# Bidirectional decay mixing, top-half token routing and a GELU feed-forward layer

A Trainium2 kernel in Tile, and a series of changes to it. Each change is traced through the code, then its result is given.

For each batch the kernel mixes tokens with forward and backward decay scans on VectorE, gates the result, stores it to `yscr`, ranks the tokens, and sends the upper half through a two-layer GELU network on TensorE with operands split into two F16 parts. Batch 0 goes through `first_tile`, eight column tiles driven by `first_cond` inside `with tc.manual_schedule():`, where every engine gets its work in the order of the code. Later batches run through `cond_steps` and `topk_steps`, one step at a time between the matmul slots of the batch before. Weight statistics come from generators of eight chunks each, and weights are converted in batch 0 and read back from DRAM scratch afterwards. Tiles of one tag share that tag's slots, a slot is freed when all accesses of its tile are done, and generated semaphores order the engines.

## The inputs

The reference program's inputs, by name, type and shape:

~~~text
x: float32 [4, 1024, 1024]
fside_BxSxS_0: float32 [4, 1024, 1024]
cond_512: float32 [4, 256]
L0_cond_w: float32 [1024]
L0_cond_u: float32 [1024]
L0_ffn_w_r: float32 [1024]
L0_ffn_b_r: float32 []
L0_ffn_w1: float32 [1024, 4096]
L0_ffn_b1: float32 [4096]
L0_ffn_w2: float32 [4096, 1024]
L0_ffn_b2: float32 [1024]
~~~

## The kernel

This version passes the check below.

~~~python
from contextlib import ExitStack
from itertools import chain
import numpy as np
import concourse.bass as bass
import concourse.tile as tile
from concourse import bass_isa, mybir
from concourse.masks import make_identity
from concourse._compat import with_exitstack
F32 = mybir.dt.float32
F16 = mybir.dt.float16
BF16 = mybir.dt.bfloat16
I32 = mybir.dt.int32
AF = mybir.ActivationFunctionType
ALU = mybir.AluOpType
AX = mybir.AxisListType
PSUM = bass.MemoryType.PSUM
DRAM = bass.MemoryType.DRAM
B, T, C, F, TD = 4, 1024, 1024, 4096, 256
K = T // 2
P = 128
NT = T // P
NC = C // P
NF = F // P
NS = K // P
G = 2
FG = NF // G
E30 = float(np.exp(np.float32(30.0)))
@with_exitstack
def adaln_ffn(ctx, tc, x, f, cond, cw, cu, w_r, b_r, w1, b1, w2, b2, out):
    nc = tc.nc
    V, A, PE, PL, SP = nc.vector, nc.scalar, nc.tensor, nc.gpsimd, nc.sync
    const = ctx.enter_context(tc.tile_pool(name="const", bufs=1))
    sm = ctx.enter_context(tc.tile_pool(name="sm", bufs=2))
    dram = ctx.enter_context(tc.tile_pool(name="dram", bufs=1, space=DRAM))
    wpool = ctx.enter_context(tc.tile_pool(name="wpool", bufs=4))
    rawp = ctx.enter_context(tc.tile_pool(name="rawp", bufs=3))
    first = ExitStack()
    pp1 = first.enter_context(tc.tile_pool(name="pp1", bufs=1))
    pp2 = first.enter_context(tc.tile_pool(name="pp2", bufs=2))
    pq = first.enter_context(tc.tile_pool(name="pq", bufs=1, space=PSUM))
    x_rows = x.rearrange("b t c -> (b t) c")
    out_rows = out.rearrange("b t c -> (b t) c")
    yscr = [dram.tile([T, C], F32, name=f"yscr{b}") for b in range(B)]
    w1s = [dram.tile([P, 4096], F16, name=f"w1s{i}") for i in range(16)]
    w2s = [dram.tile([P, 4096], F16, name=f"w2s{i}") for i in range(16)]
    ident = const.tile([P, P], F32, name="ident")
    make_identity(nc, ident)
    ones = const.tile([P, P], F32, name="ones")
    PL.memset(ones, 1.0)
    iota = const.tile([P, K], F16, name="iota")
    PL.iota(iota, pattern=[[1, K]], base=0, channel_multiplier=0, allow_small_or_imprecise_dtypes=True)
    tok = const.tile([P, NT], F16, name="tok")
    PL.iota(tok, pattern=[[P, NT]], base=0, channel_multiplier=1, allow_small_or_imprecise_dtypes=True)
    above = const.tile([P, P], F32, name="above")
    PL.affine_select(above, ones, pattern=[[1, P]], compare_op=ALU.is_gt, fill=0.0, base=0, channel_multiplier=-1)
    one = const.tile([P, 1], F16, name="one")
    PL.memset(one, 1.0)
    ngd = const.tile([P, 2], F32, name="ngd")
    PL.memset(ngd[:, 0:1], -1e-8)
    PL.memset(ngd[:, 1:2], 1e-8)
    junk_a = const.tile([P, T], BF16, name="junk_a")
    junk_v = const.tile([P, T], BF16, name="junk_v")
    cols = const.tile([P, NF + 2 * NC], F32, name="cols")
    b1c = cols[:, 0:NF]
    wc = cols[:, NF : NF + NC]
    uc = cols[:, NF + NC : NF + 2 * NC]
    small = pp1.tile([NF + 2 * NC, P], F32, name="small")
    cnd = pp1.tile([P, B, TD], F32, name="cnd")
    wr_b = const.tile([P, C], F32, name="wr_b")
    b2_b = const.tile([P, C], F32, name="b2_b")
    br_b = const.tile([P, 1], F32, name="br_b")
    def small_inputs():
        A.dma_start(out=small[0:NF, :], in_=b1.rearrange("(a p) -> a p", p=P))
        A.dma_start(out=small[NF : NF + NC, :], in_=cw.rearrange("(a p) -> a p", p=P))
        A.dma_start(out=small[NF + NC : NF + 2 * NC, :], in_=cu.rearrange("(a p) -> a p", p=P))
        A.dma_start(out=cnd, in_=cond.rearrange("(o b) t -> o b t", o=1).to_broadcast([P, B, TD]))
        A.dma_start(out=wr_b, in_=w_r.rearrange("(o c) -> o c", o=1).to_broadcast([P, C]))
        A.dma_start(out=b2_b, in_=b2.rearrange("(o c) -> o c", o=1).to_broadcast([P, C]))
        A.dma_start(out=br_b, in_=b_r.rearrange("(o c) -> o c", o=1).to_broadcast([P, 1]))
        psm = pq.tile([P, NF + 2 * NC], F32, name="psm", tag="num")
        PE.transpose(psm, small, ident[0 : NF + 2 * NC, 0 : NF + 2 * NC])
        V.tensor_copy(cols, psm)
    def step(gen):
        return next(gen, "end") if gen is not None else "end"
    def pow2_scale(dst, src, name):
        t = sm.tile([P, 1], I32, name=f"pw_t{name}", tag="pw_t")
        e = sm.tile([P, 2], I32, name=f"pw_e{name}", tag="pw_e")
        V.tensor_scalar(t, src.bitcast(I32), 23, None, ALU.logical_shift_right)
        V.tensor_scalar(t, t, 1, None, ALU.add)
        V.tensor_scalar(t, t, 1, None, ALU.logical_shift_right)
        V.tensor_scalar(e[:, 0:1], t, -1, 205, ALU.mult, ALU.add)
        V.tensor_scalar(e[:, 1:2], t, 49, None, ALU.add)
        V.tensor_scalar(dst.bitcast(I32), e, 23, None, ALU.logical_shift_left)
    def sum_all(dst, src, pool=None, tag="pm"):
        r = sm.tile([P, 1], F32, name="sa_r")
        V.tensor_reduce(r, src, AX.X, ALU.add)
        ps = (pool or pm).tile([P, 1], F32, name="sa_ps", tag=tag)
        PE.matmul(ps, ones, r, start=True, stop=True)
        V.tensor_copy(dst, ps)
    dec = const.tile([P, B, NC], F32, name="dec")
    ngc = const.tile([P, B], F32, name="ngc")
    b1n = const.tile([P, 1], F32, name="b1n")
    def decays():
        csum = const.tile([P, B], F32, name="csum")
        V.tensor_reduce(csum, cnd, AX.X, ALU.add)
        tf = const.tile([P, B], F32, name="tf")
        A.activation(tf, csum, AF.Tanh, scale=0.5)
        V.tensor_scalar(tf, tf, 0.5, 0.5, ALU.mult, ALU.add)
        dsc = const.tile([P, B], F32, name="dsc")
        V.tensor_scalar(dsc, tf, 0.5, 0.5, ALU.mult, ALU.add)
        V.tensor_scalar(ngc, tf, -0.1, -0.4, ALU.mult, ALU.add)
        dw = const.tile([P, NC], F32, name="dw")
        A.activation(dw, wc, AF.Exp)
        A.activation(dw, dw, AF.Exp, scale=-1.0)
        for b in range(B):
            V.tensor_scalar(dec[:, b, :], dw, dsc[:, b : b + 1], None, ALU.mult)
        b1s = sm.tile([P, 1], F32, name="b1s", bufs=1)
        A.activation(junk_a[:, 0:NF], b1c, AF.Square, accum_out=b1s)
        sum_all(b1n, b1s, pq, "num")
    w1r = w1.rearrange("(kc p) (i c) -> i p kc c", p=P, c=2 * P)
    w2r = w2.rearrange("(i a p) (h c) -> h i p a c", p=P, a=4, h=2)
    frob = [[const.tile([P, 1], F32, name=f"frob{k}{g}") for g in range(G)] for k in range(2)]
    wsc = [[const.tile([P, 2], F32, name=f"wsc{k}{g}") for g in range(G)] for k in range(2)]
    NCH = 16 // G
    def wload(k, i, name):
        raw = rawp.tile([P, 2048], F32, name=f"{name}{k}_{i}", tag="raw")
        if k == 0:
            SP.dma_start(out=raw.rearrange("p (a c) -> p a c", a=8), in_=w1r[i])
        else:
            SP.dma_start(out=raw.rearrange("p (a c) -> p a c", a=4), in_=w2r[i % 2, i // 2])
        return raw
    def weight_stats(k, g, pool=None, tag="pm"):
        st = const.tile([P, NCH], F32, name=f"st{k}{g}")
        raws = [wload(k, g * NCH, "raws")]
        for i in range(NCH):
            yield
            if i + 1 < NCH:
                raws.append(wload(k, g * NCH + i + 1, "raws"))
            A.activation(raws[i], raws[i], AF.Square, accum_out=st[:, i : i + 1])
        yield
        sum_all(frob[k][g], st, pool, tag)
        pow2_scale(wsc[k][g], frob[k][g], f"w{k}{g}")
    state = [dict() for _ in range(B)]
    def cond_tile(b, ct):
        st = state[b]
        if ct == 0:
            st["scp"] = sm.tile([P, NT, NC], F32, name="scp")
            st["sqp"] = sm.tile([P, NC], F32, name="sqp")
        cs = slice(ct * P, (ct + 1) * P)
        d = dec[:, b, ct : ct + 1]
        db_ = d.to_broadcast([P, T])
        v = {}
        def load():
            v["fk"] = cp2.tile([P, NT, P], F32, name="fk", tag="fk")
            SP.dma_start(out=v["fk"], in_=f[b].rearrange("(n p) c -> p n c", p=P)[:, :, cs])
            v["xs"] = cp2.tile([P, NT, P], F32, name="xs", bufs=3)
            SP.dma_start(out=v["xs"], in_=x[b].rearrange("(n p) c -> p n c", p=P)[:, :, cs])
        def s0():
            v["kps"] = kps = pc.tile([P, T], F32, name="kps", tag="pc")
            for n in range(NT):
                PE.transpose(kps[:, n * P : (n + 1) * P], v["fk"][:, n, :], ident)
            v["ek"] = cp1.tile([P, T], F32, name="ek")
            A.activation(v["ek"], kps, AF.Exp)
            v["eu"] = cp1.tile([P, T], F32, name="eu")
            A.activation(v["eu"], kps, AF.Exp, bias=uc[:, ct : ct + 1])
        def s1():
            v["ekv"] = cp1.tile([P, T], F32, name="ekv")
            V.scalar_tensor_tensor(v["ekv"], v["ek"], E30, v["kps"], ALU.min, ALU.mult)
            v["euv"] = cp1.tile([P, T], F32, name="euv")
            V.scalar_tensor_tensor(v["euv"], v["eu"], E30, v["kps"], ALU.min, ALU.mult)
            V.tensor_scalar(v["ek"], v["ek"], E30, None, ALU.min)
            SP.dma_start(out=out[b].rearrange("(n p) c -> p n c", p=P)[:, :, cs], in_=v["xs"])
        def scan2(fw, bw, src):
            v[fw] = cp1.tile([P, T], F32, name=fw)
            V.tensor_tensor_scan(v[fw], db_, v[src], 0.0, ALU.mult, ALU.add)
            v[bw] = cp1.tile([P, T + 1], F32, name=bw)
            PL.memset(v[bw][:, T : T + 1], 0.0)
            V.tensor_tensor_scan(v[bw][:, 0:T][:, ::-1], db_, v[src][:, ::-1], 0.0, ALU.mult, ALU.add)
        def s2():
            scan2("df", "bb", "ek")
        def s3():
            scan2("nf", "nb", "ekv")
        def s4():
            df = v["df"]
            V.scalar_tensor_tensor(df, v["bb"][:, 1 : T + 1], d, df, ALU.mult, ALU.add)
            V.scalar_tensor_tensor(df, v["eu"], E30, df, ALU.min, ALU.add)
            V.tensor_scalar(df, df, 1e-8, None, ALU.max)
            v["r0"] = r0 = cp1.tile([P, T], F32, name="r0")
            A.preload_act_table_set("natural_log_exp_and_others")
            A.activation(r0, df, AF.Ln)
            A.activation(r0, r0, AF.Exp, scale=-1.0)
        def s4b():
            nf = v["nf"]
            V.scalar_tensor_tensor(nf, v["nb"][:, 1 : T + 1], d, nf, ALU.mult, ALU.add)
            V.tensor_tensor(nf, nf, v["euv"], ALU.add)
        def s5():
            df, nf, r0 = v["df"], v["nf"], v["r0"]
            V.tensor_tensor(df, df, r0, ALU.mult)
            V.scalar_tensor_tensor(nf, nf, ngc[:, b : b + 1], r0, ALU.mult, ALU.mult)
            V.scalar_tensor_tensor(nf, df, 2.0, nf, ALU.subtract, ALU.mult)
        def s6():
            v["qps"] = qps = pc.tile([P, NT, P], F32, name="qps", tag="pc")
            for n in range(NT):
                PE.transpose(qps[:, n, :], v["nf"][:, n * P : (n + 1) * P], ident)
            v["y"] = cp1.tile([P, NT, P], F32, name="y")
            A.activation(v["y"], v["xs"], AF.Tanh, scale=0.5)
        def s7():
            y = v["y"]
            V.scalar_tensor_tensor(y, y, 1.0, v["qps"], ALU.add, ALU.mult)
            for n in range(NT):
                V.scalar_tensor_tensor(
                    junk_v[:, n * P : (n + 1) * P], y[:, n, :], 1.0, wr_b[:, cs], ALU.mult, ALU.mult,
                    accum_out=st["scp"][:, n, ct : ct + 1],
                )
            A.activation(junk_a[:, 0:T], y.rearrange("p n c -> p (n c)"), AF.Square, accum_out=st["sqp"][:, ct : ct + 1])
        def s8():
            SP.dma_start(out=yscr[b].rearrange("(n p) c -> p n c", p=P)[:, :, cs], in_=v["y"])
        v.update(load=load, s0=s0, s1=s1, s2=s2, s3=s3, s4=s4, s4b=s4b, s5=s5, s6=s6, s7=s7, s8=s8)
        return v
    def cond_steps(b):
        tiles = [cond_tile(b, ct) for ct in range(NC)]
        tiles[0]["load"]()
        tiles[0]["s0"]()
        for i in range(NC + 1):
            t = tiles[i] if i < NC else None
            p = tiles[i - 1] if i else None
            if t:
                if i + 1 < NC:
                    tiles[i + 1]["load"]()
                t["s1"]()
                yield
            if p:
                p["s6"]()
            if t:
                t["s2"]()
                yield
                t["s4"]()
                yield
                t["s3"]()
                yield
            if p:
                p["s7"]()
            if t:
                t["s4b"]()
            yield
            if p:
                p["s8"]()
            if t:
                if i + 1 < NC:
                    tiles[i + 1]["s0"]()
                t["s5"]()
                yield
    def first_tile(ct):
        b = 0
        st = state[0]
        cs = slice(ct * P, (ct + 1) * P)
        d = dec[:, 0, ct : ct + 1]
        db_ = d.to_broadcast([P, T])
        v = {}
        def load():
            v["fk"] = pp2.tile([P, NT, P], F32, name="fk0")
            SP.dma_start(out=v["fk"], in_=f[b].rearrange("(n p) c -> p n c", p=P)[:, :, cs])
            v["xs"] = pp2.tile([P, NT, P], F32, name="xs0", bufs=3)
            SP.dma_start(out=v["xs"], in_=x[b].rearrange("(n p) c -> p n c", p=P)[:, :, cs])
        def s0():
            v["kps"] = kps = pq.tile([P, T], F32, name="kps0")
            for n in range(NT):
                PE.transpose(kps[:, n * P : (n + 1) * P], v["fk"][:, n, :], ident)
            v["ek"] = pp2.tile([P, T], F32, name="ek0")
            A.activation(v["ek"], kps, AF.Exp)
            v["eu"] = pp2.tile([P, T], F32, name="eu0")
            A.activation(v["eu"], kps, AF.Exp, bias=uc[:, ct : ct + 1])
            PL.tensor_scalar(v["ek"], v["ek"], E30, None, ALU.min)
            PL.tensor_scalar(v["eu"], v["eu"], E30, None, ALU.min)
            v["y"] = pp2.tile([P, NT, P], F32, name="y0", bufs=3)
            A.activation(v["y"], v["xs"], AF.Tanh, scale=0.5)
        def scan2(fw, bw, src):
            v[fw] = pp2.tile([P, T], F32, name=fw + "0")
            V.tensor_tensor_scan(v[fw], db_, v[src], 0.0, ALU.mult, ALU.add)
            v[bw] = pp2.tile([P, T + 1], F32, name=bw + "0")
            PL.memset(v[bw][:, T : T + 1], 0.0)
            V.tensor_tensor_scan(v[bw][:, 0:T][:, ::-1], db_, v[src][:, ::-1], 0.0, ALU.mult, ALU.add)
        def sums(name, fw, bw, last):
            v[name] = ps = pq.tile([P, NT, P], F32, name=name, bufs=2 if name == "den" else 1)
            for n in range(NT):
                sl = slice(n * P, (n + 1) * P)
                PE.matmul(ps[:, n, :], v[fw][:, sl], ident, start=True, stop=False)
                PE.matmul(ps[:, n, :], v[bw][:, n * P + 1 : (n + 1) * P + 1], v["dg"], start=False, stop=False)
                PE.matmul(ps[:, n, :], v[last][:, sl], ident, start=False, stop=True)
        def s1():
            v["ekv"] = pp1.tile([P, T], F32, name="ekv0")
            V.tensor_tensor(v["ekv"], v["ek"], v["kps"], ALU.mult)
            v["euv"] = pp2.tile([P, T], F32, name="euv0")
            V.tensor_tensor(v["euv"], v["eu"], v["kps"], ALU.mult)
            SP.dma_start(out=out[b].rearrange("(n p) c -> p n c", p=P)[:, :, cs], in_=v["xs"])
        def s2():
            v["dg"] = dg = pp2.tile([P, P], F32, name="dg0")
            PL.tensor_scalar(dg, ident, d, None, ALU.mult)
            scan2("df", "bb", "ek")
            scan2("nf", "nb", "ekv")
            sums("den", "df", "bb", "eu")
            sums("num", "nf", "nb", "euv")
        def s3():
            v["r0"] = r0 = pp1.tile([P, NT, P], F32, name="r00")
            A.preload_act_table_set("natural_log_exp_and_others")
            A.activation(r0, v["den"], AF.Relu, bias=ngd[:, 0:1])
            A.activation(r0, r0, AF.Ln, bias=ngd[:, 1:2])
            A.activation(r0, r0, AF.Exp, scale=-1.0)
        def s4():
            r0, y = v["r0"], v["y"]
            v["e"] = e = pp1.tile([P, NT, P], F32, name="e0")
            V.scalar_tensor_tensor(e, v["den"], 1e-8, r0, ALU.max, ALU.mult)
            V.scalar_tensor_tensor(r0, v["num"], ngc[:, b : b + 1], r0, ALU.mult, ALU.mult)
            V.scalar_tensor_tensor(e, e, 2.0, r0, ALU.subtract, ALU.mult)
            V.scalar_tensor_tensor(y, y, 1.0, e, ALU.add, ALU.mult)
            SP.dma_start(out=yscr[b].rearrange("(n p) c -> p n c", p=P)[:, :, cs], in_=y)
            for n in range(NT):
                V.scalar_tensor_tensor(
                    junk_v[:, n * P : (n + 1) * P], y[:, n, :], 1.0, wr_b[:, cs], ALU.mult, ALU.mult,
                    accum_out=st["scp"][:, n, ct : ct + 1],
                )
            A.activation(junk_a[:, 0:T], y.rearrange("p n c -> p (n c)"), AF.Square, accum_out=st["sqp"][:, ct : ct + 1])
        v.update(load=load, s0=s0, s1=s1, s2=s2, s3=s3, s4=s4)
        return v
    def first_cond(extra):
        st = state[0]
        st["scp"] = sm.tile([P, NT, NC], F32, name="scp")
        st["sqp"] = sm.tile([P, NC], F32, name="sqp")
        tiles = [first_tile(ct) for ct in range(NC)]
        tiles[0]["load"]()
        small_inputs()
        tiles[1]["load"]()
        tiles[0]["s0"]()
        decays()
        step(extra)
        for i in range(NC):
            if i + 2 < NC:
                tiles[i + 2]["load"]()
            tiles[i]["s1"]()
            if i:
                tiles[i - 1]["s3"]()
            if i + 1 < NC:
                tiles[i + 1]["s0"]()
            step(extra)
            tiles[i]["s2"]()
            if i:
                tiles[i - 1]["s4"]()
        step(extra)
        tiles[-1]["s3"]()
        tiles[-1]["s4"]()
    def topk_steps(b):
        st = state[b]
        sc = sm.tile([P, NT], F32, name="sc")
        V.tensor_reduce(sc, st["scp"], AX.X, ALU.add)
        V.tensor_scalar(sc, sc, br_b, None, ALU.add)
        m = sm.tile([P, 1], F32, name="m")
        V.tensor_reduce(m, st["sqp"], AX.X, ALU.add)
        st["ma"] = ma = sm.tile([P, 1], F32, name="ma")
        PL.partition_all_reduce(ma, m, P, bass_isa.ReduceOp.max)
        sps = pc.tile([P, T], F32, name="sps", tag="pc")
        for n in range(NT):
            PE.transpose(sps[:, n * P : (n + 1) * P], sc[:, n : n + 1].to_broadcast([P, P]), ident)
        st["ysc"] = ysc = sm.tile([P, 2], F32, name="ysc")
        pow2_scale(ysc, ma, f"y{b}")
        row = cp1.tile([P, T], F32, name="row", tag="euv")
        A.activation(row[:, 0 : T // 2], sps[:, 0 : T // 2], AF.Copy)
        V.tensor_copy(row[:, T // 2 : T], sps[:, T // 2 : T])
        yield
        rk = pm.tile([P, NT], F32, name="rk", tag="pm")
        for n in range(NT):
            s = sc[:, n : n + 1]
            lo, hi = n * P, (n + 1) * P
            bt = cp2.tile([P, T + P], F16, name="bt")
            V.tensor_scalar(bt[:, 0:hi], row[:, 0:hi], s, None, ALU.is_lt)
            if hi < T:
                V.tensor_scalar(bt[:, hi:T], row[:, hi:T], s, None, ALU.is_le)
            V.scalar_tensor_tensor(bt[:, T : T + P], row[:, lo:hi], s, above, ALU.is_equal, ALU.mult)
            for i in range(NT):
                PE.matmul(rk[:, i : i + 1], bt[:, i * P : (i + 1) * P], one, start=(n == 0 and i == 0), stop=False)
            PE.matmul(rk[:, n : n + 1], bt[:, T : T + P], one, start=False, stop=(n == NT - 1))
            if n % 4 == 3:
                yield
        rank = sm.tile([P, NT], F32, name="rank")
        V.tensor_copy(rank, rk)
        ips = pm.tile([P, NS], F32, name="ips", tag="pm")
        for n in range(NT):
            hot = cp2.tile([P, K], F16, name="hot")
            V.tensor_scalar(hot, iota, rank[:, n : n + 1], None, ALU.is_equal)
            for s in range(NS):
                PE.matmul(
                    ips[:, s : s + 1], hot[:, s * P : (s + 1) * P], tok[:, n : n + 1],
                    start=(n == 0 and s == 0), stop=(n == NT - 1 and s == NS - 1),
                )
        st["idx"] = idx = sm.tile([P, NS], I32, name="idx")
        V.tensor_copy(idx, ips)
        st["idg"] = idg = sm.tile([P, NS], I32, name="idg", bufs=3)
        V.tensor_scalar(idg, ips, float(b * T), None, ALU.add)
        ysel = [None] * NS
        def gather(s):
            if b == 0:
                ysel[s] = ffn.tile([P, C], F32, name=f"ysel{s}", tag=f"xb{s}")
            else:
                ysel[s] = cp2.tile([P, C], F32, name=f"ysel{s}", tag="fk")
            PL.indirect_dma_start(
                out=ysel[s], out_offset=None, in_=yscr[b],
                in_offset=bass.IndirectOffsetOnAxis(ap=idx[:, s : s + 1], axis=0),
                bounds_check=T - 1, oob_is_err=False,
            )
        ahead = NS if b == 0 else 2
        for s in range(ahead):
            gather(s)
        yield
        yield
        st["xT"] = xT = ffn.tile([P, NC, 2, K], F16, name="xT")
        for s in range(NS):
            for h in range(2):
                ps = pm.tile([P, 4, P], F32, name="xps", tag="pm")
                for k in range(4):
                    kc = h * 4 + k
                    PE.transpose(ps[:, k, :], ysel[s][:, kc * P : (kc + 1) * P], ident)
                hi = xT[:, h * 4 : h * 4 + 4, 0, s * P : (s + 1) * P]
                lo = xT[:, h * 4 : h * 4 + 4, 1, s * P : (s + 1) * P]
                A.activation(hi, ps, AF.Copy, scale=st["ysc"][:, 0:1])
                V.scalar_tensor_tensor(lo, ps, st["ysc"][:, 0:1], hi, ALU.mult, ALU.subtract)
            if s + ahead < NS:
                gather(s + ahead)
            yield
    def base_load(b):
        st = state[b]
        st["xb"] = []
        for s in range(NS):
            t = ffn.tile([P, C], F32, name=f"xb{s}")
            PL.indirect_dma_start(
                out=t, out_offset=None, in_=x_rows,
                in_offset=bass.IndirectOffsetOnAxis(ap=st["idg"][:, s : s + 1], axis=0),
                bounds_check=B * T - 1, oob_is_err=False,
            )
            st["xb"].append(t)
    def base_bias(b, s):
        t = state[b]["xb"][s]
        V.tensor_tensor(t, t, b2_b, ALU.add)
    def h_scale(b, g):
        st = state[b]
        hb = sm.tile([P, 1], F32, name="hb")
        V.tensor_scalar(hb, st["ma"], frob[0][g], b1n, ALU.mult, ALU.add)
        V.tensor_scalar(hb, hb, 2.0, None, ALU.mult)
        hsc = sm.tile([P, 2], F32, name="hsc", bufs=3)
        pow2_scale(hsc, hb, f"h{b}{g}")
        iv1 = sm.tile([P, 1], F32, name="iv1", bufs=3)
        V.tensor_tensor(iv1, st["ysc"][:, 1:2], wsc[0][g][:, 1:2], ALU.mult)
        st["hsc"], st["iv1"] = hsc, iv1
    order = []
    for g in range(G):
        order += [(0, g * NCH + i) for i in range(NCH)]
        order += [(1, (g * NCH // 2 + i) * 2 + h) for h in range(2) for i in range(NCH // 2)]
    NO = len(order)
    wt_of = {}
    def fetch(n):
        if n >= NO * B or n in wt_of:
            return
        b, (k, i) = n // NO, order[n % NO]
        if b == 0:
            wt_of[n] = [wload(k, i, "raw"), None]
        else:
            wt = wpool.tile([P, 2, 2048], F16, name=f"w{k}_{i}", tag="w")
            SP.dma_start(out=wt.rearrange("p a c -> p (a c)"), in_=(w1s, w2s)[k][i])
            wt_of[n] = [None, wt]
    def convert(n, part):
        if n >= NO:
            return
        k, i = order[n]
        g = i // NCH
        if part == 0:
            wt_of[n][1] = wpool.tile([P, 2, 2048], F16, name=f"w{k}_{i}", tag="w")
        raw, wt = wt_of[n]
        sl = slice(part * 1024, part * 1024 + 1024)
        s = wsc[k][g][:, 0:1]
        A.activation(wt[:, 0, sl], raw[:, sl], AF.Copy, scale=s)
        V.scalar_tensor_tensor(wt[:, 1, sl], raw[:, sl], s, wt[:, 0, sl], ALU.mult, ALU.subtract)
    def store(n):
        if 0 <= n < NO:
            k, i = order[n]
            SP.dma_start(out=(w1s, w2s)[k][i], in_=wt_of[n][1].rearrange("p a c -> p (a c)"))
    def l1_slot(b, g, n, j, fl):
        st = state[b]
        fc = g * FG + fl
        wt = wt_of[n][1].rearrange("p l (k c) -> p l k c", k=8)
        xT, hsc, iv1 = st["xT"], st["hsc"], st["iv1"]
        ps = pm.tile([P, K], F32, name="l1", tag="pm")
        js = slice(j * P, (j + 1) * P)
        for kc in range(NC):
            PE.matmul(ps, wt[:, 0, kc, js], xT[:, kc, 0, :], start=(kc == 0), stop=False)
            PE.matmul(ps, wt[:, 0, kc, js], xT[:, kc, 1, :], start=False, stop=False)
            PE.matmul(ps, wt[:, 1, kc, js], xT[:, kc, 0, :], start=False, stop=(kc == NC - 1))
        ht = ffn.tile([P, 2, K], F16, name=f"h{fl}")
        st["hs"].append(ht)
        h32 = h32p.tile([P, K], F32, name="h32")
        def act():
            A.activation(h32, ps, AF.Gelu_apprx_tanh, bias=b1c[:, fc : fc + 1], scale=iv1)
            A.activation(ht[:, 0, :], h32, AF.Copy, scale=hsc[:, 0:1])
        def dve():
            V.scalar_tensor_tensor(ht[:, 1, :], h32, hsc[:, 0:1], ht[:, 0, :], ALU.mult, ALU.subtract)
        return act, dve
    def l2_slot(b, g, n, i, half, j):
        st = state[b]
        hs = st["hs"]
        wt = wt_of[n][1].rearrange("p l (a c) -> p l a c", a=4)
        last_i = i == NCH // 2 - 1
        for s in (2 * j, 2 * j + 1):
            if i == 0:
                st["acc"][s] = pm.tile([P, 512], F32, name="acc", tag="pm")
            acc = st["acc"][s]
            ss = slice(s * P, (s + 1) * P)
            for a in range(4):
                ht = hs[4 * i + a]
                PE.matmul(acc, ht[:, 0, ss], wt[:, 0, a, :], start=(i == 0 and a == 0), stop=False)
                PE.matmul(acc, ht[:, 0, ss], wt[:, 1, a, :], start=False, stop=False)
                PE.matmul(acc, ht[:, 1, ss], wt[:, 0, a, :], start=False, stop=(last_i and a == 3))
        if not last_i:
            return None
        iv2, hsl = st["iv2"], slice(half * 512, (half + 1) * 512)
        pairs = [(st["xb"][s], st["acc"][s]) for s in (2 * j, 2 * j + 1)]
        def fin():
            for xb, acc in pairs:
                V.scalar_tensor_tensor(xb[:, hsl], acc, iv2, xb[:, hsl], ALU.mult, ALU.add)
        return fin
    def scatter(b, s):
        st = state[b]
        PL.indirect_dma_start(
            out=out_rows, out_offset=bass.IndirectOffsetOnAxis(ap=st["idg"][:, s : s + 1], axis=0),
            in_=st["xb"][s], in_offset=None, bounds_check=B * T - 1, oob_is_err=False,
        )
    stats = weight_stats(0, 0, pq, "kps0")
    with tc.manual_schedule():
        first_cond(stats)
        while step(stats) != "end":
            pass
        first.close()
        pc = ctx.enter_context(tc.tile_pool(name="pc", bufs=1, space=PSUM))
        pm = ctx.enter_context(tc.tile_pool(name="pm", bufs=6, space=PSUM))
        ffn = ctx.enter_context(tc.tile_pool(name="ffn", bufs=1))
        h32p = ctx.enter_context(tc.tile_pool(name="h32p", bufs=2))
        cp1 = ctx.enter_context(tc.tile_pool(name="cp1", bufs=1))
        cp2 = ctx.enter_context(tc.tile_pool(name="cp2", bufs=2))
        fetch(0)
        fetch(1)
        stats = weight_stats(1, 0)
        step(stats)
        for n, _ in enumerate(topk_steps(0)):
            if n == 0:
                h_scale(0, 0)
            if n == 3:
                for p in range(2):
                    convert(0, p)
    tc.no_sync_barrier()
    later = []
    for b in range(B):
        st = state[b]
        st["acc"] = [None] * NS
        base_load(b)
        nxt = chain(cond_steps(b + 1), topk_steps(b + 1)) if b + 1 < B else None
        s = 0
        for g in range(G):
            st["hs"] = []
            work = [("l1", i, j, 0) for i in range(NCH) for j in range(2)]
            work += [("l2", i, j, h) for h in range(2) for i in range(NCH // 2) for j in range(2)]
            for kind, i, j, half in work:
                n = b * NO + s // 2
                if j == 0:
                    fetch(n + 2)
                    if n + 3 >= NO:
                        fetch(n + 3)
                if kind == "l2" and i == 0 and half == 0 and j == 0:
                    st["iv2"] = sm.tile([P, 1], F32, name="iv2")
                    V.tensor_tensor(st["iv2"], st["hsc"][:, 1:2], wsc[1][g][:, 1:2], ALU.mult)
                acts, dves = [q for q in later if q[0] == "a"], [q for q in later if q[0] == "v"]
                fins = [q for q in later if q[0] == "f"]
                later = []
                for q in acts + fins:
                    q[1]()
                if kind == "l1":
                    act, dve = l1_slot(b, g, n, j, 2 * i + j)
                    later += [("a", act), ("v", dve)]
                else:
                    fin = l2_slot(b, g, n, i, half, j)
                    if fin:
                        later.append(("f", fin))
                if n + 1 < NO:
                    convert(n + 1, j)
                if b == 0:
                    if j == 1:
                        store(n)
                    if s in (15, 31):
                        stats = weight_stats(*((0, 1) if s == 15 else (1, 1)))
                        step(stats)
                    elif s % 3 != 2:
                        step(stats)
                if nxt is not None:
                    step(nxt)
                for q in dves:
                    q[1]()
                if 4 <= s < 4 + NS:
                    base_bias(b, s - 4)
                if s == 30:
                    h_scale(b, 1)
                if s == 63 and b + 1 < B:
                    while step(nxt) != "end":
                        pass
                    h_scale(b + 1, 0)
                s += 1
        for q in later:
            q[1]()
        later = []
        for q in range(NS):
            scatter(b, q)
_INS = [
    'x', 'fside_BxSxS_0', 'cond_512', 'L0_cond_w', 'L0_cond_u', 'L0_ffn_w_r', 'L0_ffn_b_r',
    'L0_ffn_w1', 'L0_ffn_b1', 'L0_ffn_w2', 'L0_ffn_b2',
]
_OUTS = [((4, 1024, 1024), 'float32')]
def kernel(**inputs):
    import numpy as _np
    import concourse.bacc as _bacc
    import concourse.tile as _tile
    from concourse import mybir as _mybir
    from concourse.bass_utils import run_bass_kernel_spmd as _run
    nc = _bacc.Bacc("TRN2", target_bir_lowering=False, num_devices=1)
    arrays, args = {}, []
    for name in _INS:
        a = _np.ascontiguousarray(inputs[name])
        if a.ndim == 0:
            a = a.reshape(1)
        arrays[f"in_{name}_dram"] = a
        args.append(nc.dram_tensor(f"in_{name}_dram", a.shape, _mybir.dt.from_np(a.dtype), kind="ExternalInput").ap())
    for i, (shape, dtype) in enumerate(_OUTS):
        dt = _mybir.dt.from_np(_np.dtype(dtype))
        args.append(nc.dram_tensor(f"out_{i}_dram", shape, dt, kind="ExternalOutput").ap())
    with _tile.TileContext(nc) as tc:
        adaln_ffn(tc, *args)
    r = _run(nc, [arrays], core_ids=[0])
    got = tuple(r.results[0][f"out_{i}_dram"] for i in range(len(_OUTS)))
    return got[0]
~~~

## The check

Each version is built for the chip and then run in the instruction-level simulator with its race detector on. The run must end, and the outputs must be finite and agree with the reference within bounds. A version can fail by a data race (a PSUM bank conflict among them), a semaphore race, a deadlock, NaN or inf, wrong values, a read of memory that it has not written, or a refusal by the build. The simulator fills memory that was never written with NaN and refuses most reads of bytes that still belong to an earlier tile. Tile gives a tile its slot at its first write; tiles of one tag take their slots in the order in which the code first writes them, while other ready work may be reordered; a deadlock over slots is found when the kernel is built.

## Change 1, to the kernel above

~~~diff
--- before.py
+++ after.py
@@ -278,7 +278,7 @@
             v[fw] = pp2.tile([P, T], F32, name=fw + "0")
             V.tensor_tensor_scan(v[fw], db_, v[src], 0.0, ALU.mult, ALU.add)
             v[bw] = pp2.tile([P, T + 1], F32, name=bw + "0")
-            PL.memset(v[bw][:, T : T + 1], 0.0)
+            V.memset(v[bw][:, T : T + 1], 0.0)
             V.tensor_tensor_scan(v[bw][:, 0:T][:, ::-1], db_, v[src][:, ::-1], 0.0, ALU.mult, ALU.add)
         def sums(name, fw, bw, last):
             v[name] = ps = pq.tile([P, NT, P], F32, name=name, bufs=2 if name == "den" else 1)
@@ -530,7 +530,7 @@
             out=out_rows, out_offset=bass.IndirectOffsetOnAxis(ap=st["idg"][:, s : s + 1], axis=0),
             in_=st["xb"][s], in_offset=None, bounds_check=B * T - 1, oob_is_err=False,
         )
-    stats = weight_stats(0, 0, pq, "kps0")
+    stats = weight_stats(0, 0, pq, "num")
     with tc.manual_schedule():
         first_cond(stats)
         while step(stats) != "end":
~~~

The change moves the memset of the last column of `v[bw]` in `first_tile` from GpSimd to the Vector engine, and puts the `sa_ps` tile of the first `weight_stats` under tag `num` instead of `kps0`. Two things are to be checked: whether the last tile's `num` can be released before `sa_ps` needs its slot, and whether the backward scan still leaves column `T` zero.

`weight_stats(0, 0, pq, "num")` covers NCH = 8 chunks, so nine calls end in a `yield` and the tenth runs `sum_all`. `first_cond` calls `step(extra)` once after `decays()`, eight times in the loop and once behind it: the tenth call precedes `tiles[-1]["s4"]()`. Tag `num` has one slot. Tile 7's `num` took it in `s2`, and its reader is `V.scalar_tensor_tensor(r0, v["num"], ngc[:, b : b + 1], r0, ALU.mult, ALU.mult)` in that `s4`.

Under `with tc.manual_schedule():` each engine keeps the code's order. The matmul into `sa_ps` waits for the one `num` slot. The slot waits for the `s4` product on VectorE. The product stands behind `V.tensor_copy(dst, ps)`, which waits for the matmul. The circle is closed.

`V.memset(v[bw][:, T : T + 1], 0.0)` writes column 1024 and the reversed scan writes columns 0 to 1023. The zero therefore stays for the matmul that reads columns 897 to 1024, and this place holds; the `num` circle alone leaves no schedule.

Verdict: it deadlocks.

Result: the version deadlocked.

~~~text
DeadlockException: Deadlock detected!
Tile sa_ps_1058 (needed by I-1059, InstMatmult from kernel.py::98) is waiting for a slot of tag 'num' of pool 'pq' (bufs=1); all of that tag's slots are held by num_1016.
If the tiles on a line above must be live at the same time, raise bufs= for their tag or give some of them another tag.
  line 638, in kernel: with _tile.TileContext(nc) as tc:
~~~

## Change 2, to the kernel above

~~~diff
--- before.py
+++ after.py
@@ -272,7 +272,7 @@
             A.activation(v["eu"], kps, AF.Exp, bias=uc[:, ct : ct + 1])
             PL.tensor_scalar(v["ek"], v["ek"], E30, None, ALU.min)
             PL.tensor_scalar(v["eu"], v["eu"], E30, None, ALU.min)
-            v["y"] = pp2.tile([P, NT, P], F32, name="y0", bufs=3)
+            v["y"] = pp2.tile([P, NT, P], F32, name="y0", bufs=4)
             A.activation(v["y"], v["xs"], AF.Tanh, scale=0.5)
         def scan2(fw, bw, src):
             v[fw] = pp2.tile([P, T], F32, name=fw + "0")
@@ -295,10 +295,11 @@
             SP.dma_start(out=out[b].rearrange("(n p) c -> p n c", p=P)[:, :, cs], in_=v["xs"])
         def s2():
             v["dg"] = dg = pp2.tile([P, P], F32, name="dg0")
-            PL.tensor_scalar(dg, ident, d, None, ALU.mult)
+            V.tensor_scalar(dg, ident, d, None, ALU.mult)
             scan2("df", "bb", "ek")
             scan2("nf", "nb", "ekv")
             sums("den", "df", "bb", "eu")
+        def s2b():
             sums("num", "nf", "nb", "euv")
         def s3():
             v["r0"] = r0 = pp1.tile([P, NT, P], F32, name="r00")
@@ -307,20 +308,24 @@
             A.activation(r0, r0, AF.Ln, bias=ngd[:, 1:2])
             A.activation(r0, r0, AF.Exp, scale=-1.0)
         def s4():
-            r0, y = v["r0"], v["y"]
+            r0 = v["r0"]
             v["e"] = e = pp1.tile([P, NT, P], F32, name="e0")
             V.scalar_tensor_tensor(e, v["den"], 1e-8, r0, ALU.max, ALU.mult)
+        def s4b():
+            r0, y, e = v["r0"], v["y"], v["e"]
             V.scalar_tensor_tensor(r0, v["num"], ngc[:, b : b + 1], r0, ALU.mult, ALU.mult)
             V.scalar_tensor_tensor(e, e, 2.0, r0, ALU.subtract, ALU.mult)
             V.scalar_tensor_tensor(y, y, 1.0, e, ALU.add, ALU.mult)
             SP.dma_start(out=yscr[b].rearrange("(n p) c -> p n c", p=P)[:, :, cs], in_=y)
+        def s5():
+            y = v["y"]
             for n in range(NT):
                 V.scalar_tensor_tensor(
                     junk_v[:, n * P : (n + 1) * P], y[:, n, :], 1.0, wr_b[:, cs], ALU.mult, ALU.mult,
                     accum_out=st["scp"][:, n, ct : ct + 1],
                 )
             A.activation(junk_a[:, 0:T], y.rearrange("p n c -> p (n c)"), AF.Square, accum_out=st["sqp"][:, ct : ct + 1])
-        v.update(load=load, s0=s0, s1=s1, s2=s2, s3=s3, s4=s4)
+        v.update(load=load, s0=s0, s1=s1, s2=s2, s2b=s2b, s3=s3, s4=s4, s4b=s4b, s5=s5)
         return v
     def first_cond(extra):
         st = state[0]
@@ -341,13 +346,23 @@
                 tiles[i - 1]["s3"]()
             if i + 1 < NC:
                 tiles[i + 1]["s0"]()
+            if i:
+                tiles[i - 1]["s2b"]()
             step(extra)
             tiles[i]["s2"]()
             if i:
                 tiles[i - 1]["s4"]()
+            if i > 1:
+                tiles[i - 2]["s5"]()
+            if i:
+                tiles[i - 1]["s4b"]()
         step(extra)
         tiles[-1]["s3"]()
+        tiles[-1]["s2b"]()
+        tiles[-2]["s5"]()
         tiles[-1]["s4"]()
+        tiles[-1]["s4b"]()
+        tiles[-1]["s5"]()
     def topk_steps(b):
         st = state[b]
         sc = sm.tile([P, NT], F32, name="sc")
~~~

The change splits `s2` and `s4` of `first_tile` into `s2`, `s2b`, `s4`, `s4b` and `s5`, staggers them in `first_cond`, builds `dg0` on the Vector engine and gives `y0` four buffers. Two things are to be checked: whether each `y0` slot is freed by `s5` before `s0` needs it, and whether `nf0`, `nb0`, `euv0` and `dg0` stay live until `s2b` reads them.

Tile k's `y0` is first written in `s0`, in iteration k-1 (before the loop for tile 0). Its store is in `s4b`, iteration k+1, and its last readers are in `s5`, called by `tiles[i - 2]["s5"]()` in iteration k+2. When iteration i reaches `tiles[i + 1]["s0"]()`, tiles i-2, i-1 and i are still live, and the new one makes four. Four slots exist: tile 4, in iteration 3, takes the slot that tile 0 left in iteration 2, and tile 7, in iteration 6, the one that tile 3 left in iteration 5.

`nf0`, `nb0` and `dg0` are written in `s2` of iteration k and `euv0` in `s1` of iteration k; `s2b` reads all four in iteration k+1. Each tag has two slots, so iteration k+1 fills the other one, and tile k's slot is wanted again only in iteration k+2, behind `s2b`.

`num` has one slot: `s2b` of tile i-1 writes it in iteration i, after `s4b` of tile i-2 read it in iteration i-1. Behind the loop `s2b`, `s4b` and `s5` run for tile 7 and `s5` for tile 6, so every sum is complete.

Verdict: it passes the check.

Result: the version passed the check.

## Change 3, to the kernel above

~~~diff
--- before.py
+++ after.py
@@ -65,21 +65,20 @@
     wc = cols[:, NF : NF + NC]
     uc = cols[:, NF + NC : NF + 2 * NC]
     small = pp1.tile([NF + 2 * NC, P], F32, name="small")
+    A.dma_start(out=small[0:NF, :], in_=b1.rearrange("(a p) -> a p", p=P))
+    A.dma_start(out=small[NF : NF + NC, :], in_=cw.rearrange("(a p) -> a p", p=P))
+    A.dma_start(out=small[NF + NC : NF + 2 * NC, :], in_=cu.rearrange("(a p) -> a p", p=P))
     cnd = pp1.tile([P, B, TD], F32, name="cnd")
+    A.dma_start(out=cnd, in_=cond.rearrange("(o b) t -> o b t", o=1).to_broadcast([P, B, TD]))
     wr_b = const.tile([P, C], F32, name="wr_b")
+    A.dma_start(out=wr_b, in_=w_r.rearrange("(o c) -> o c", o=1).to_broadcast([P, C]))
     b2_b = const.tile([P, C], F32, name="b2_b")
+    A.dma_start(out=b2_b, in_=b2.rearrange("(o c) -> o c", o=1).to_broadcast([P, C]))
     br_b = const.tile([P, 1], F32, name="br_b")
-    def small_inputs():
-        A.dma_start(out=small[0:NF, :], in_=b1.rearrange("(a p) -> a p", p=P))
-        A.dma_start(out=small[NF : NF + NC, :], in_=cw.rearrange("(a p) -> a p", p=P))
-        A.dma_start(out=small[NF + NC : NF + 2 * NC, :], in_=cu.rearrange("(a p) -> a p", p=P))
-        A.dma_start(out=cnd, in_=cond.rearrange("(o b) t -> o b t", o=1).to_broadcast([P, B, TD]))
-        A.dma_start(out=wr_b, in_=w_r.rearrange("(o c) -> o c", o=1).to_broadcast([P, C]))
-        A.dma_start(out=b2_b, in_=b2.rearrange("(o c) -> o c", o=1).to_broadcast([P, C]))
-        A.dma_start(out=br_b, in_=b_r.rearrange("(o c) -> o c", o=1).to_broadcast([P, 1]))
-        psm = pq.tile([P, NF + 2 * NC], F32, name="psm", tag="num")
-        PE.transpose(psm, small, ident[0 : NF + 2 * NC, 0 : NF + 2 * NC])
-        V.tensor_copy(cols, psm)
+    A.dma_start(out=br_b, in_=b_r.rearrange("(o c) -> o c", o=1).to_broadcast([P, 1]))
+    psm = pq.tile([P, NF + 2 * NC], F32, name="psm", tag="num")
+    PE.transpose(psm, small, ident[0 : NF + 2 * NC, 0 : NF + 2 * NC])
+    V.tensor_copy(cols, psm)
     def step(gen):
         return next(gen, "end") if gen is not None else "end"
     def pow2_scale(dst, src, name):
@@ -272,7 +271,7 @@
             A.activation(v["eu"], kps, AF.Exp, bias=uc[:, ct : ct + 1])
             PL.tensor_scalar(v["ek"], v["ek"], E30, None, ALU.min)
             PL.tensor_scalar(v["eu"], v["eu"], E30, None, ALU.min)
-            v["y"] = pp2.tile([P, NT, P], F32, name="y0", bufs=3)
+            v["y"] = pp2.tile([P, NT, P], F32, name="y0", bufs=4)
             A.activation(v["y"], v["xs"], AF.Tanh, scale=0.5)
         def scan2(fw, bw, src):
             v[fw] = pp2.tile([P, T], F32, name=fw + "0")
@@ -289,9 +288,11 @@
                 PE.matmul(ps[:, n, :], v[last][:, sl], ident, start=False, stop=True)
         def s1():
             v["ekv"] = pp1.tile([P, T], F32, name="ekv0")
-            V.tensor_tensor(v["ekv"], v["ek"], v["kps"], ALU.mult)
+            V.scalar_tensor_tensor(v["ekv"], v["ek"], E30, v["kps"], ALU.min, ALU.mult)
             v["euv"] = pp2.tile([P, T], F32, name="euv0")
-            V.tensor_tensor(v["euv"], v["eu"], v["kps"], ALU.mult)
+            V.scalar_tensor_tensor(v["euv"], v["eu"], E30, v["kps"], ALU.min, ALU.mult)
+            PL.tensor_scalar(v["ek"], v["ek"], E30, None, ALU.min)
+            PL.tensor_scalar(v["eu"], v["eu"], E30, None, ALU.min)
             SP.dma_start(out=out[b].rearrange("(n p) c -> p n c", p=P)[:, :, cs], in_=v["xs"])
         def s2():
             v["dg"] = dg = pp2.tile([P, P], F32, name="dg0")
@@ -328,15 +329,15 @@
         st["sqp"] = sm.tile([P, NC], F32, name="sqp")
         tiles = [first_tile(ct) for ct in range(NC)]
         tiles[0]["load"]()
-        small_inputs()
         tiles[1]["load"]()
         tiles[0]["s0"]()
-        decays()
-        step(extra)
         for i in range(NC):
             if i + 2 < NC:
                 tiles[i + 2]["load"]()
             tiles[i]["s1"]()
+            if i == 0:
+                decays()
+                step(extra)
             if i:
                 tiles[i - 1]["s3"]()
             if i + 1 < NC:
@@ -345,7 +346,6 @@
             tiles[i]["s2"]()
             if i:
                 tiles[i - 1]["s4"]()
-        step(extra)
         tiles[-1]["s3"]()
         tiles[-1]["s4"]()
     def topk_steps(b):
@@ -360,12 +360,12 @@
         sps = pc.tile([P, T], F32, name="sps", tag="pc")
         for n in range(NT):
             PE.transpose(sps[:, n * P : (n + 1) * P], sc[:, n : n + 1].to_broadcast([P, P]), ident)
-        st["ysc"] = ysc = sm.tile([P, 2], F32, name="ysc")
-        pow2_scale(ysc, ma, f"y{b}")
         row = cp1.tile([P, T], F32, name="row", tag="euv")
         A.activation(row[:, 0 : T // 2], sps[:, 0 : T // 2], AF.Copy)
         V.tensor_copy(row[:, T // 2 : T], sps[:, T // 2 : T])
         yield
+        st["ysc"] = ysc = sm.tile([P, 2], F32, name="ysc")
+        pow2_scale(ysc, ma, f"y{b}")
         rk = pm.tile([P, NT], F32, name="rk", tag="pm")
         for n in range(NT):
             s = sc[:, n : n + 1]
@@ -530,29 +530,26 @@
             out=out_rows, out_offset=bass.IndirectOffsetOnAxis(ap=st["idg"][:, s : s + 1], axis=0),
             in_=st["xb"][s], in_offset=None, bounds_check=B * T - 1, oob_is_err=False,
         )
-    stats = weight_stats(0, 0, pq, "kps0")
-    with tc.manual_schedule():
-        first_cond(stats)
-        while step(stats) != "end":
-            pass
-        first.close()
-        pc = ctx.enter_context(tc.tile_pool(name="pc", bufs=1, space=PSUM))
-        pm = ctx.enter_context(tc.tile_pool(name="pm", bufs=6, space=PSUM))
-        ffn = ctx.enter_context(tc.tile_pool(name="ffn", bufs=1))
-        h32p = ctx.enter_context(tc.tile_pool(name="h32p", bufs=2))
-        cp1 = ctx.enter_context(tc.tile_pool(name="cp1", bufs=1))
-        cp2 = ctx.enter_context(tc.tile_pool(name="cp2", bufs=2))
-        fetch(0)
-        fetch(1)
-        stats = weight_stats(1, 0)
-        step(stats)
-        for n, _ in enumerate(topk_steps(0)):
-            if n == 0:
-                h_scale(0, 0)
-            if n == 3:
-                for p in range(2):
-                    convert(0, p)
-    tc.no_sync_barrier()
+    stats = weight_stats(0, 0, pq, "num")
+    first_cond(stats)
+    while step(stats) != "end":
+        pass
+    first.close()
+    pc = ctx.enter_context(tc.tile_pool(name="pc", bufs=1, space=PSUM))
+    pm = ctx.enter_context(tc.tile_pool(name="pm", bufs=6, space=PSUM))
+    ffn = ctx.enter_context(tc.tile_pool(name="ffn", bufs=1))
+    h32p = ctx.enter_context(tc.tile_pool(name="h32p", bufs=2))
+    cp1 = ctx.enter_context(tc.tile_pool(name="cp1", bufs=1))
+    cp2 = ctx.enter_context(tc.tile_pool(name="cp2", bufs=2))
+    fetch(0)
+    fetch(1)
+    stats = weight_stats(1, 0)
+    step(stats)
+    for n, _ in enumerate(topk_steps(0)):
+        if n == 3:
+            convert(0, 0)
+            convert(0, 1)
+    h_scale(0, 0)
     later = []
     for b in range(B):
         st = state[b]
~~~

The change drops `manual_schedule` and the barrier, loads the small inputs earlier, clamps `ek0` and `eu0` in `s1` too, and moves `decays`, `h_scale`, `pow2_scale` and the first statistics' sum. Two things are to be checked: whether `psm`, `sa_ps` and each `num` take their shared slot without a circular wait, and whether `ysc` and `wsc` are written before every reader in code order.

Tag `num` has one slot, first written in this order: `psm`, the `sa_ps` of `decays()`, eight `num`, the `sa_ps` of `weight_stats`. A `V.tensor_copy` frees each of the first two. `num` of tile i waits for `s4` of tile i-1, which uses that tile's `den`, `num`, `r00`, `y0` and `e0` and nothing of a later tile. `first_cond` makes nine `step(extra)` calls; the tenth, which runs `sum_all`, comes from `while step(stats) != "end":`, behind `tiles[-1]["s4"]()`. No holder waits on a later tile of the tag, so no circle forms.

`ysc` is written behind the first `yield`, ahead of the `hi` and `lo` lines of the same generator. `h_scale(0, 0)` stands behind the whole loop, and `h_scale(b + 1, 0)` behind the drained `nxt`. `wsc[0][0]` is written in the `while` loop, before `convert(0, 0)`. In batch 0 the tenth steps fall at s = 12, 28 and 45, and the first conversions that need `wsc[1][0]`, `wsc[0][1]` and `wsc[1][1]` at s = 14, 30 and 46.

`cols` precedes `s0`, `decays()` precedes `s2`, and a repeated minimum with `E30` changes no value.

Verdict: it passes the check.

Result: the version passed the check.

## Change 4, to the kernel above

~~~diff
--- before.py
+++ after.py
@@ -272,7 +272,7 @@
             A.activation(v["eu"], kps, AF.Exp, bias=uc[:, ct : ct + 1])
             PL.tensor_scalar(v["ek"], v["ek"], E30, None, ALU.min)
             PL.tensor_scalar(v["eu"], v["eu"], E30, None, ALU.min)
-            v["y"] = pp2.tile([P, NT, P], F32, name="y0", bufs=3)
+            v["y"] = pp2.tile([P, NT, P], F32, name="y0")
             A.activation(v["y"], v["xs"], AF.Tanh, scale=0.5)
         def scan2(fw, bw, src):
             v[fw] = pp2.tile([P, T], F32, name=fw + "0")
@@ -530,7 +530,7 @@
             out=out_rows, out_offset=bass.IndirectOffsetOnAxis(ap=st["idg"][:, s : s + 1], axis=0),
             in_=st["xb"][s], in_offset=None, bounds_check=B * T - 1, oob_is_err=False,
         )
-    stats = weight_stats(0, 0, pq, "kps0")
+    stats = weight_stats(0, 0, pq, "num")
     with tc.manual_schedule():
         first_cond(stats)
         while step(stats) != "end":
~~~

The change gives `y0` the pool's default of two buffers instead of three and puts the `sa_ps` tile of the first `weight_stats` under tag `num`. Two things are to be checked: whether `s0` can write a new `y0` without waiting on an `s4` queued behind it, and whether `sa_ps` can take the `num` slot without waiting on the last tile's `s4`.

`pp2` has `bufs=2`, so `y0` now has two slots. Tile 0's `y0` is written before the loop, tile 1's in iteration 0, and tile 2's by `tiles[i + 1]["s0"]()` in iteration 1. The call `tiles[i - 1]["s4"]()`, which finishes tile 0, comes later in iteration 1.

Under `with tc.manual_schedule():` ScalarE receives its work in code order, and the Trainium skill, in "PSUM — Partial Sum Buffer", calls its queue strict FIFO. The Tanh into the third `y0` waits for tile 0's slot. That slot is released only after every access of tile 0's `y0`, and the last one in `s4` is the `AF.Square` activation, also on ScalarE, behind the Tanh. Two slots are held, a third is wanted, and the engine waits for its own later instruction.

`sa_ps` is written by the tenth `step(extra)`, ahead of tile 7's `s4`, which alone frees the single `num` slot. `V.tensor_copy(dst, ps)` stands before that `s4` on VectorE, so a second circle exists. It lies behind iteration 7; the `y0` circle in iteration 1 is met first.

Verdict: it deadlocks.

Result: the version deadlocked.

~~~text
DeadlockException: Deadlock detected!
Tile y0_335 (needed by I-336, InstActivation from kernel.py::276) is waiting for a slot of tag 'y0' (without tag= or offset=, a tile's tag is its name) of pool 'pp2' (bufs=2); all of that tag's slots are held by y0_188, y0_239.
If the tiles on a line above must be live at the same time, raise bufs= for their tag or give some of them another tag.
  line 638, in kernel: with _tile.TileContext(nc) as tc:
~~~

## Change 5, on top of change 3

~~~diff
--- before.py
+++ after.py
@@ -151,6 +151,8 @@
         v = {}
         def load():
             v["fk"] = cp2.tile([P, NT, P], F32, name="fk", tag="fk")
+            if b == 1 and ct < 2:
+                PL.tensor_copy(v["fk"][:, 0, 0:NS], state[0]["idx"])
             SP.dma_start(out=v["fk"], in_=f[b].rearrange("(n p) c -> p n c", p=P)[:, :, cs])
             v["xs"] = cp2.tile([P, NT, P], F32, name="xs", bufs=3)
             SP.dma_start(out=v["xs"], in_=x[b].rearrange("(n p) c -> p n c", p=P)[:, :, cs])
@@ -269,9 +271,7 @@
             A.activation(v["ek"], kps, AF.Exp)
             v["eu"] = pp2.tile([P, T], F32, name="eu0")
             A.activation(v["eu"], kps, AF.Exp, bias=uc[:, ct : ct + 1])
-            PL.tensor_scalar(v["ek"], v["ek"], E30, None, ALU.min)
-            PL.tensor_scalar(v["eu"], v["eu"], E30, None, ALU.min)
-            v["y"] = pp2.tile([P, NT, P], F32, name="y0", bufs=4)
+            v["y"] = pp2.tile([P, NT, P], F32, name="y0")
             A.activation(v["y"], v["xs"], AF.Tanh, scale=0.5)
         def scan2(fw, bw, src):
             v[fw] = pp2.tile([P, T], F32, name=fw + "0")
~~~

The change copies `idx` into the first two `fk` tiles of batch 1 before their loads, drops the clamps of `ek0` and `eu0` from `s0`, and gives `y0` two buffers. Two things are to be checked: whether the scheduler can release a `y0` through `s4` before `s0` needs its slot, and whether `ek0` and `eu0` are clamped before each use that requires it.

The version it starts from has no `with tc.manual_schedule():`, so ready work may pass work that waits. In iteration i the Tanh of `tiles[i + 1]["s0"]()` wants a third `y0` while tiles i-1 and i hold the two slots. `s4` of tile i-1 stands later in the code, but, constants and sums apart, the tiles it reads are that tile's `den`, `num`, `r00` and `y0`, all written by lines before that `s0`. The one tag it opens is `e0`, which `s0` never touches, so the order of first writes does not hold it back. It can go ahead, and its last `y0` access frees the slot.

`s1` forms `ekv0` and `euv0` with `ALU.min` against `E30` inside the product, so unclamped inputs are harmless there. The two `PL.tensor_scalar` lines behind them clamp `ek0` and `eu0` in place, and the remaining readers, the scan of `ek` and the `den` sums with `eu`, are in `s2`, after `s1`. Every use sees the minimum.

The copy of `idx` fills NS = 4 columns of `fk`; the load behind it overwrites the whole tile. `topk_steps(0)` has written `idx` before `cond_steps(1)` begins.

Verdict: it passes the check.

Result: the version passed the check.

## Change 6, on top of change 2

~~~diff
--- before.py
+++ after.py
@@ -289,9 +289,11 @@
                 PE.matmul(ps[:, n, :], v[last][:, sl], ident, start=False, stop=True)
         def s1():
             v["ekv"] = pp1.tile([P, T], F32, name="ekv0")
-            V.tensor_tensor(v["ekv"], v["ek"], v["kps"], ALU.mult)
+            V.scalar_tensor_tensor(v["ekv"], v["ek"], E30, v["kps"], ALU.min, ALU.mult)
             v["euv"] = pp2.tile([P, T], F32, name="euv0")
-            V.tensor_tensor(v["euv"], v["eu"], v["kps"], ALU.mult)
+            V.scalar_tensor_tensor(v["euv"], v["eu"], E30, v["kps"], ALU.min, ALU.mult)
+            PL.tensor_scalar(v["ek"], v["ek"], E30, None, ALU.min)
+            PL.tensor_scalar(v["eu"], v["eu"], E30, None, ALU.min)
             SP.dma_start(out=out[b].rearrange("(n p) c -> p n c", p=P)[:, :, cs], in_=v["xs"])
         def s2():
             v["dg"] = dg = pp2.tile([P, P], F32, name="dg0")
~~~

The change makes `s1` of `first_tile` apply the `E30` minimum inside the products for `ekv0` and `euv0`, then clamp `ek0` and `eu0` again in place on GpSimd. Two things are to be checked: whether the in-place clamps are ordered after the products and before the readers in `s2`, and whether clamping in both `s0` and `s1` leaves the values unchanged.

`s1` first issues the two `V.scalar_tensor_tensor` products, which read `ek0` and `eu0`, and then the two `PL.tensor_scalar` clamps, which write the same tiles. The write after read is a tracked dependence, so GpSimd waits for VectorE. `s2` comes later in the same iteration: the scans read `ek` on VectorE and the `den` sums read `eu` on TensorE, and both wait for the clamps. The clamps wait for products already ahead of the scans on VectorE, and on GpSimd they precede the next tile's `s0`, so no circle arises. `ek0` and `eu0` have two slots; tile k's last reads are in iteration k, and tile k+2 is written in iteration k+1.

`s0` leaves both tiles at or below `E30`. The minimum inside the product then returns its input, and the multiplication with `kps` is the one done before. The second clamp returns its input as well. The Trainium skill, in "PSUM — Partial Sum Buffer", allows VectorE one tensor input from PSUM; here `kps` is that one and `ek` or `eu` lies in SBUF.

Verdict: it passes the check.

Result: the version passed the check.
